# A change to a kernel

A Trainium2 kernel in raw Bass. Each change is traced through the code before it is run; then its result is given, and at the end why.

## The inputs

From the reference program:

~~~python
kernel_name = 'mk_conv_attn_hybrid_d2_conv_nchw128_r4_524494'
~~~

The reference program's inputs, by name, type and shape:

~~~text
x: float32 [8, 32, 16, 16]
L0_conv_w_off: float32 [18, 32, 3, 3]
L0_conv_b_off: float32 [18]
L0_conv_w_dcn: float32 [32, 32, 3, 3]
L1_attn_v_matrix: float32 [4, 8, 1, 32, 32]
L1_attn_q_matrix: float32 [4, 8, 1, 32, 32]
L1_ffn_gate_w: float32 [16, 32]
L1_ffn_gate_b: float32 [16]
L1_ffn_weight1: float32 [16, 33, 128]
L1_ffn_weight2: float32 [16, 129, 32]
~~~

## The kernel

This version passes the check below. Parts that the changes do not touch are left out, as marked.

~~~python
from contextlib import ExitStack
import numpy as np
import concourse.bass as bass
from concourse import mybir
F32 = mybir.dt.float32
ACT = mybir.ActivationFunctionType
ALU = mybir.AluOpType
AX = mybir.AxisListType
B, C, H, W = 8, 32, 16, 16
T = H * W
TAPS, KS = 9, 3
LAYERS, HEADS = 4, 8
E, HID, TOPK = 16, 128, 8
GN_EPS = LN_EPS = 1e-5
P = 128
GB = P // C
G = B // GB
PAIRS = GB // 2
BR = 4
BLOCKS = H // BR
BP = BR * W
UNITS = PAIRS * BLOCKS
WR = P // W
# ... lines 24 to 26 left out
OC = 2 * TAPS
RING = 3
def constants():
# ... lines 30 to 42 left out
    y = row_in_block[:, None, None] + BR * np.arange(BLOCKS)[None, :, None] + (k // KS - 1)[None, None]
    t["dy_local"] = y[..., None] - (np.array(LOCAL_ROWS)[None, :, None, None] + np.arange(WR))
    t["dy_dense"] = y[..., None] - np.arange(H)
    t["layer_identity"] = (ch[:, None] == np.arange(C))
    t["image_expert"] = np.repeat(img[:, None] == np.arange(GB), E, axis=1)
    t["spread"] = (ch[:, None] == ch[None, :])
# ... lines 49 to 59 stand in the diff
    with ExitStack() as ctx:
        def sb(name, shape):
            return ctx.enter_context(nc.sbuf_tensor(name, shape, F32))
        def sem(name):
            return ctx.enter_context(nc.semaphore(name))
        table = sb("table", [P, all_w])
        at = {}
# ... lines 67 to 70 left out
        ident = at["identity"]
        same_image3 = at["same_image"].rearrange("p (b c) -> p b c", b=GB)
        x_in = [sb(f"x_in{g}", [P, T]) for g in range(G)]
        w_off = sb("w_off", [P, TAPS, GB * OC])
        b_off = sb("b_off", [P, 1])
        w_k47 = sb("w_k47", [P, 2, C])
        w_k8 = sb("w_k8", [P, P])
        q_t = sb("q_t", [P, LAYERS, HEADS * C])
        v_t = sb("v_t", [P, LAYERS, HEADS, C])
        gate_w = sb("gate_w", [P, GB * E])
        gate_b = sb("gate_b", [P, 1])
        w1 = sb("w1", [P, E // 4, HID])
        b1 = sb("b1", [E, HID])
        w2 = sb("w2", [P, E, C])
        b2 = sb("b2", [P, C])
        gn_stats = sb("gn_stats", [P, G, 6])
        gn_mv = sb("gn_mv", [P, G, 2])
        gn_r = sb("gn_r", [P, G, 5])
        gn_pad = [sb(f"gn_pad{g}", [P, H + 2, W + 2]) for g in range(G)]
# ... lines 90 to 98 stand in the diff
        samp8 = sb("samp8", [P, T])
        x1 = [sb(f"x1_{g}", [P, T]) for g in range(G)]
        ln_c = [sb(f"ln_c{g}", [P, T]) for g in range(G)]
        ln_sq = [sb(f"ln_sq{g}", [P, T]) for g in range(G)]
        ln_s = [sb(f"ln_s{g}", [P, 2, 7, 2 * GB]) for g in range(G)]
        z_t = [[sb(f"z_t{n}_{g}", [P, 2, P]) for g in range(G)] for n in range(2)]
        z = [[sb(f"z{n}_{g}", [P, T]) for g in range(G)] for n in range(2)]
        gram = [sb(f"gram{g}", [P, P]) for g in range(G)]
        qg = [sb(f"qg{g}", [P, HEADS * C]) for g in range(G)]
        step = [sb(f"step{g}", [P, C]) for g in range(G)]
        step_d = [sb(f"step_d{g}", [P, P]) for g in range(G)]
        ga_m = [sb(f"ga_m{g}", [P, 2, C]) for g in range(G)]
        map_d = [sb(f"map_d{g}", [P, P]) for g in range(G)]
        x2 = [sb(f"x2_{g}", [P, T]) for g in range(G)]
        logit = sb("logit", [P, T])
# ... lines 114 to 119 left out
        route = sb("route", [P, T])
        route_t = sb("route_t", [P, 2, P])
# ... lines 122 to 127 left out
        ex_d = sb("ex_d", [P, GB, C])
        y = [sb(f"y{g}", [P, T]) for g in range(G)]
        bank = [ctx.enter_context(nc.psum_tensor(f"bank{i}", [P, 512], F32)) for i in range(8)]
        ring = bank[:RING]
# ... lines 132 to 162 stand in the diff
            sp.dma_start(table[:, :first_w], ap["table"][:, :first_w]).then_inc(s["tab0_in"], 16)
            sp.dma_start(x_in[1][:], ap["x"][1]).then_inc(s["x1_in"], 16)
            sp.dma_start(table[:, first_w:], ap["table"][:, first_w:]).then_inc(s["tab1_in"], 16)
            sp.dma_start(w_k47[:], ap["w_k47"]).then_inc(s["wk_in"], 16)
            sp.dma_start(w_k8[:], ap["w_k8"]).then_inc(s["wk_in"], 16)
            sp.dma_start(q_t[:], ap["q_t"]).then_inc(s["qv_in"], 16)
            sp.dma_start(v_t[:], ap["v_t"]).then_inc(s["qv_in"], 16)
            sp.dma_start(gate_w[:], ap["gate_w"]).then_inc(s["ffn_in"], 16)
            sp.dma_start(gate_b[:], ap["gate_b"]).then_inc(s["ffn_in"], 16)
# ... lines 172 to 181 left out
        def _(pool):
            for g in range(G):
                pool.memset(gn_pad[g][:], 0.0).then_inc(s["pad_set"], 1)
        @block.vector
        def _(dve):
            count = [0]
            def link(ins):
                count[0] += 1
                ins.then_inc(s["dve"], 1)
                dve.wait_ge(s["dve"], count[0])
            def newton(r, v, tmp, final, signal):
                link(dve.scalar_tensor_tensor(out=tmp, in0=r, scalar=-0.5, in1=r, op0=ALU.mult, op1=ALU.mult))
                link(dve.tensor_tensor(tmp, tmp, v, ALU.mult))
                ins = dve.scalar_tensor_tensor(out=final, in0=tmp, scalar=1.5, in1=r, op0=ALU.add, op1=ALU.mult)
                link(ins) if signal is None else ins.then_inc(signal, 1)
            def group_norm(g):
                dve.wait_ge(s["x0_in"] if g == 0 else s["x1_in"], 16)
                link(dve.bn_stats(gn_stats[:, g, :], x_in[g][:]))
                link(dve.bn_aggr(gn_mv[:, g, :], gn_stats[:, g, :]))
                r = gn_r
                dve.tensor_scalar(r[:, g, 0:1], gn_mv[:, g, 1:2], GN_EPS, None, ALU.add).then_inc(s["gn_var"], 1)
                dve.wait_ge(s["gn_var"], g + 1)
                dve.wait_ge(s["gn_std"], g + 1)
                link(dve.reciprocal(r[:, g, 2:3], r[:, g, 1:2]))
                newton(r[:, g, 2:3], r[:, g, 0:1], r[:, g, 3:4], r[:, g, 4:5], None)
                dve.wait_ge(s["pad_set"], g + 1)
                dve.tensor_scalar(gn_pad[g][:, 1:H + 1, 1:W + 1], x_in[g][:].rearrange("p (h w) -> p h w", h=H),
                                  gn_mv[:, g, 0:1], r[:, g, 4:5], ALU.subtract, ALU.mult).then_inc(s["gn_done"], 1)
                dve.tensor_scalar(gn[g][:], x_in[g][:], gn_mv[:, g, 0:1], r[:, g, 4:5], ALU.subtract,
# ... lines 211 to 253 stand in the diff
                for i in range(2):
                    dve.tensor_copy(samp[:, i].rearrange("p k t -> p (k t)"), smp_ps[i][:]).then_inc(s["smp_done"], 1)
# ... lines 256 to 273 stand in the diff
                newton(st[:, 4, :], st[:, 2, :], st[:, 5, :], st[:, 6, :], None)
                dve.wait_ge(s["ln_c"], i + 1)
                dve.tensor_tensor(seg(z_t[n][g][:].rearrange("p h q -> p (h q)")), seg(ln_c[g][:]),
                                  st[:, 6, :].unsqueeze(2).broadcast_to([P, 2 * GB, C]),
                                  ALU.mult).then_inc(s["zt_done"], 1)
            def spread_diag(out, compact, signal):
                dve.tensor_tensor(out.rearrange("p (b c) -> p b c", b=GB),
                                  compact.unsqueeze(1).broadcast_to([P, GB, C]), same_image3,
# ... lines 282 to 311 stand in the diff
                dve.wait_ge(s["top_done"], 1)
                dve.tensor_scalar(neg_max[:], top[:, 0:1], -1.0, None, ALU.mult).then_inc(s["top_done"], 1)
                link(dve.match_replace(logit_r[:], top[:], logit[:], -3.0e38))
                link(dve.tensor_tensor(chosen[:], logit[:], logit_r[:], ALU.not_equal))
                dve.wait_ge(s["prob_done"], 1)
                link(dve.reciprocal(prob_s[:, 1:2], prob_s[:, 0:1]))
# ... lines 318 to 324 stand in the diff
                                  ALU.mult).then_inc(s["pl_done"], 1)
                dve.wait_ge(s["sp_mm"], 1)
                dve.tensor_tensor(pool_e[:].rearrange("p i (j r) -> p (i j) r", r=4),
                                  bank[1][:, 0:P].rearrange("p (n r) -> p n r", r=4),
                                  at["quarter"].unsqueeze(1).broadcast_to([P, P // 4, 4]),
                                  ALU.mult).then_inc(s["sp_done"], 1)
# ... lines 331 to 335 left out
                dve.tensor_tensor(ex_d[:], ex_b[:].unsqueeze(1).broadcast_to([P, GB, C]),
                                  at["own_image"].unsqueeze(2).broadcast_to([P, GB, C]),
                                  ALU.mult).then_inc(s["ex_done"], 1)
                for g in range(G):
                    dve.wait_ge(s["y_mm"], g + 1)
                    dve.tensor_tensor(y[g][:], bank[4 + g][:, 0:T], x2[g][:], ALU.add).then_inc(s["y_done"], 1)
            for g in range(G):
# ... lines 343 to 363 stand in the diff
        def _(act):
            act.dma_start(w_off[:], ap["w_off"]).then_inc(s["woff_in"], 16)
            act.dma_start(b_off[:], ap["b_off"]).then_inc(s["woff_in"], 16)
            def group_norm(g):
                act.wait_ge(s["gn_var"], g + 1)
                act.activation(gn_r[:, g, 1:2], gn_r[:, g, 0:1], ACT.Sqrt).then_inc(s["gn_std"], 1)
            def offsets(g):
# ... lines 371 to 431 stand in the diff
                           accum_out=prob_s[:, 0:1]).then_inc(s["prob_done"], 1)
            act.wait_ge(s["hid_mm"], 1)
            act.activation(hid[:], bank[2][:, 0:P], ACT.Gelu).then_inc(s["hid_done"], 1)
        @block.tensor
        def _(pe):
            def offsets(g):
# ... lines 438 to 503 stand in the diff
                        mm = pe.matmul(s8_ps[b * C:(b + 1) * C, j * BP:(j + 1) * BP], lhs, w[:, j, TAPS - 1, h, i, :],
# ... lines 505 to 516 stand in the diff
                    for k in range(2):
# ... lines 518 to 586 stand in the diff
                    for h in range(2):
                        mm = pe.matmul(bank[0][:, g * GB * E:(g + 1) * GB * E], z_t[1][g][:, h, :],
                                       route_t[:, h, g * GB * E:(g + 1) * GB * E], start=(h == 0), stop=(h == 1))
                mm.then_inc(s["pl_mm"], 1)
# ... lines 591 to 593 left out
                pe.matmul(bank[2][:, 0:P], b1[:], at["expert_columns"][0:E, :], start=True, stop=False,
                          skip_group_check=True)
                pe.wait_ge(s["sp_done"], 1)
                for j in range(E // 4):
                    mm = pe.matmul(bank[2][:, 0:P].rearrange("p (i e) -> p i e", e=E)[:, :, 4 * j:4 * j + 4],
                                   w1[:, j, :], pool_e[:, :, 4 * j:4 * j + 4], start=False, stop=(j == E // 4 - 1),
                                   skip_group_check=True)
                mm.then_inc(s["hid_mm"], 1)
# ... lines 602 to 604 left out
                pe.wait_ge(s["ex_done"], 1)
                for g in range(G):
                    r = slice(g * GB * E, (g + 1) * GB * E)
                    pe.matmul(bank[4 + g][:, 0:T], ex_d[r].rearrange("p b o -> p (b o)"), route[r, :], start=True,
# ... lines 609 to 631 stand in the diff
    import concourse.bacc as bacc
    from concourse.bass_utils import run_bass_kernel_spmd
    f = np.float32
# ... lines 635 to 652 left out
    a["q_t"] = np.tile(q, (GB, 1, 1))
    v = np.asarray(L1_attn_v_matrix)[:, :, 0].transpose(3, 0, 1, 2)
    a["v_t"] = np.tile(v, (GB, 1, 1, 1))
# ... lines 656 to 659 left out
    a["gate_b"] = np.tile(np.asarray(L1_ffn_gate_b), B).reshape(P, 1)
# ... lines 661 to 671 left out
~~~

## The check

Each version is built for the chip and then run in the instruction-level simulator with its race detector on. The run must end, and the outputs must be finite and agree with the reference within bounds. A version can fail by a data race, a semaphore race, a deadlock, NaN or inf, wrong values, a read of memory that it has not written, or a refusal by the build. The simulator fills memory that was never written with NaN and refuses most reads of bytes that still belong to an earlier tile.

## Change 1, to the kernel above

~~~diff
--- before.py
+++ after.py
@@ -49,11 +49,12 @@
     t["quarter"] = (img[:, None] == np.arange(GB))
     t["own_expert"] = (p % E)[:, None] == np.arange(E)
     t["own_image"] = (p // E % GB)[:, None] == np.arange(GB)
+    t["ones"] = np.ones((P, 1))
     t["expert_columns"] = np.zeros((P, P))
     t["expert_columns"][:E] = np.arange(E)[:, None] == (p % E)[None]
     return {n: np.ascontiguousarray(a.reshape(P, -1).astype(np.float32)) for n, a in t.items()}
 FIRST = ("identity", "pick_offsets")
-def build(nc, ap, modes=("dense", "dense")):
+def build(nc, ap):
     consts = constants()
     first_w = sum(consts[n].shape[1] for n in FIRST)
     all_w = sum(a.shape[1] for a in consts.values())
@@ -90,9 +91,12 @@
         gn = [sb(f"gn{g}", [P, T]) for g in range(G)]
         gn_t = [sb(f"gn_t{g}", [P, NW, P]) for g in range(G)]
         off = [sb(f"off{g}", [GB * OC, T]) for g in range(G)]
-        off_t = [sb(f"off_t{g}", [P, UNITS, TAPS, 2]) for g in range(G)]
-        hat_y = sb("hat_y", [P, 2, BLOCKS * TAPS * H])
-        hat_x = sb("hat_x", [P, 2, BLOCKS * TAPS * W])
+        off_t = sb("off_t", [P, G, UNITS * TAPS, 2])
+        near = sb("near", [P, G * UNITS * TAPS])
+        near_n = sb("near_n", [P, 1])
+        is_near = ctx.enter_context(nc.sbuf_tensor("is_near", [1, 1], mybir.dt.int32))
+        hat_y = sb("hat_y", [P, G, UNITS * TAPS * H])
+        hat_x = sb("hat_x", [P, G, UNITS * TAPS * W])
         hats = sb("hats", [P, 2, TAPS * T])
         wts = sb("wts", [P, 2, BLOCKS * TAPS * 2 * P])
         samp = sb("samp", [P, 2, 2, T])
@@ -132,31 +136,30 @@
         smp_ps = [bank[3], bank[4]]
         s8_ps = bank[5]
         conv_ps = bank[6]
-        misc = bank[7]
+        post = [bank[7], bank[6]]
+        z_ps = [bank[5], bank[4]]
         s = {n: sem(n) for n in (
             "x0_in", "x1_in", "tab0_in", "tab1_in", "woff_in", "wk_in", "qv_in", "ffn_in",
             "pad_set", "gn_var", "gn_std", "gn_done", "off_mm", "off_done", "gnt_mm", "gnt_done",
-            "offt_mm", "offt_done", "dist", "absd", "hat", "prod", "evac", "smp_mm", "smp_done", "co_mm", "tr_bank",
+            "offt_mm", "offt_done", "dist_x", "abs_x", "hat_x", "dist_y", "abs_y", "hat_y", "near_n", "near_mm", "near_done", "prod", "evac", "smp_mm", "smp_done", "co_mm", "tr_bank",
             "s8_done", "conv_mm", "x1_done",
             "ln_tr", "ln_c", "ln_sq", "ln_var", "ln_std", "zt_done", "z_tr", "z_done",
             "gram_mm", "gram_done", "qg_mm", "qg_done", "st_mm", "st_done", "std_done",
-            "ga_mm", "ga_done", "gm_mm", "gm_done", "map_mm", "map_done", "att_mm", "x2_done",
+            "ga_mm", "ga_done", "gm_mm", "m_done", "map_mm", "map_done", "att_mm", "x2_done",
             "lg_mm", "lg_done", "top_done", "prob_done", "route_done", "rt_mm", "rt_done",
             "pl_mm", "pl_done", "sp_mm", "sp_done", "hid_mm", "hid_done", "ex_mm", "ex_done",
             "y_mm", "y_done", "out_done", "dve", "act")}
         block = ctx.enter_context(nc.Block())
+        def each(stage, *args):
+            for g in range(G):
+                stage(*args, g)
         def windows(mode, j):
             return (j,) if mode == "local" else (0, NW - 1)
-        def wcount(g):
-            return len(windows(modes[g], 0))
-        def bank0(g, pr):
-            per = TAPS * BLOCKS // 4
-            return sum(per * PAIRS * wcount(i) for i in range(g)) + per * wcount(g) * pr
-        def banks_upto(g, pr, j):
-            n = TAPS * wcount(g) * (j + 1)
-            return bank0(g, pr) + -(-n // 4)
-        def unit(u):
-            return u // UNITS, u // BLOCKS % PAIRS, u % BLOCKS
+        def banks(mode, n, j):
+            nw = len(windows(mode, 0))
+            return n * TAPS * nw * BLOCKS // 4 + -(-TAPS * nw * (j + 1) // 4)
+        PN = G * PAIRS
+        U = PN * BLOCKS
         @block.sync
         def _(sp):
             sp.dma_start(x_in[0][:], ap["x"][0]).then_inc(s["x0_in"], 16)
@@ -211,43 +214,53 @@
                                   ALU.mult).then_inc(s["gn_done"], 1)
             def offsets(g):
                 dve.wait_ge(s["offt_mm"], g + 1)
-                dve.tensor_copy(off_t[g][:].rearrange("p u k a -> p (u k a)"),
-                                misc[:, 0:UNITS * OC]).then_inc(s["offt_done"], 1)
+                dve.tensor_copy(off_t[:, g].rearrange("p u a -> p (u a)"),
+                                bank[4 + g][:, 0:UNITS * OC]).then_inc(s["offt_done"], 1)
                 dve.wait_ge(s["offt_done"], g + 1)
-            def distances(g, pr):
-                n, rows = g * PAIRS + pr, WR if modes[g] == "local" else H
-                if n == 0:
+            def columns(g):
+                if g == 0:
                     dve.wait_ge(s["tab1_in"], 16)
-                if n >= 2:
-                    dve.wait_ge(s["prod"], BLOCKS * (n - 1))
-                o = off_t[g][:, pr * BLOCKS:(pr + 1) * BLOCKS]
-                ty = at["dy_local" if modes[g] == "local" else "dy_dense"]
                 dve.tensor_tensor(
-                    hat_y[:, n % 2, 0:BLOCKS * TAPS * rows].rearrange("p (u q) -> p u q", q=rows),
-                    ty.rearrange("p (u q) -> p u q", q=rows),
-                    o[:, :, :, 0].rearrange("p j k -> p (j k)").unsqueeze(2).broadcast_to([P, BLOCKS * TAPS, rows]),
-                    ALU.add).then_inc(s["dist"], 1)
+                    hat_x[:, g].rearrange("p (u n) -> p u n", u=UNITS).rearrange("p u (k q) -> p u k q", k=TAPS),
+                    at["dx_base"].rearrange("p (k q) -> p k q", k=TAPS).unsqueeze(1)
+                    .broadcast_to([P, UNITS, TAPS, W]),
+                    off_t[:, g, :, 1].rearrange("p (u k) -> p u k", k=TAPS).unsqueeze(3)
+                    .broadcast_to([P, UNITS, TAPS, W]),
+                    ALU.add).then_inc(s["dist_x"], 1)
+            def count_near():
+                o = off_t[:].rearrange("p g u a -> p (g u) a")[:, :, 0]
+                link(dve.tensor_tensor(near[:], o, o, ALU.mult))
+                dve.tensor_scalar(near[:], near[:], 1.0, 0.0, ALU.is_le, ALU.add,
+                                  accum_out=near_n[:]).then_inc(s["near_n"], 1)
+            def decide():
+                dve.wait_ge(s["near_mm"], 1)
+                dve.tensor_scalar(is_near[:], bank[0][0:1, 0:1], float(P * G * UNITS * TAPS), None,
+                                  ALU.is_ge).then_inc(s["near_done"], 1)
+            def rows(mode, g):
+                nr = WR if mode == "local" else H
                 dve.tensor_tensor(
-                    hat_x[:, n % 2].rearrange("p (j k q) -> p j k q", j=BLOCKS, k=TAPS),
-                    at["dx_base"].rearrange("p (k q) -> p k q", k=TAPS).unsqueeze(1)
-                    .broadcast_to([P, BLOCKS, TAPS, W]),
-                    o[:, :, :, 1].unsqueeze(3).broadcast_to([P, BLOCKS, TAPS, W]),
-                    ALU.add).then_inc(s["dist"], 1)
-            def product(g, pr, j):
-                n, rows = g * PAIRS + pr, WR if modes[g] == "local" else H
-                u = n * BLOCKS + j
-                if j == 0:
-                    dve.wait_ge(s["hat"], 2 * (n + 1))
+                    hat_y[:, g, 0:UNITS * TAPS * nr].rearrange("p (r n) -> p r n", r=PAIRS)
+                    .rearrange("p r (u q) -> p r u q", q=nr),
+                    at["dy_" + mode].rearrange("p (u q) -> p u q", q=nr).unsqueeze(1)
+                    .broadcast_to([P, PAIRS, BLOCKS * TAPS, nr]),
+                    off_t[:, g, :, 0].rearrange("p (r u) -> p r u", r=PAIRS).unsqueeze(3)
+                    .broadcast_to([P, PAIRS, BLOCKS * TAPS, nr]),
+                    ALU.add).then_inc(s["dist_y"], 1)
+            def product(mode, u):
+                nr, g, v = WR if mode == "local" else H, u // UNITS, u % UNITS
+                if v == 0:
+                    dve.wait_ge(s["hat_x"], g + 1)
+                    dve.wait_ge(s["hat_y"], g + 1)
                 if u >= 2:
-                    dve.wait_ge(s["tr_bank"], banks_upto(*unit(u - 2)))
-                hy = hat_y[:, n % 2, j * TAPS * rows:(j + 1) * TAPS * rows].rearrange("p (k q) -> p k q", k=TAPS)
-                hx = hat_x[:, n % 2, j * TAPS * W:(j + 1) * TAPS * W].rearrange("p (k q) -> p k q", k=TAPS)
+                    dve.wait_ge(s["tr_bank"], banks(mode, (u - 2) // BLOCKS, (u - 2) % BLOCKS))
+                hy = hat_y[:, g, v * TAPS * nr:(v + 1) * TAPS * nr].rearrange("p (k q) -> p k q", k=TAPS)
+                hx = hat_x[:, g, v * TAPS * W:(v + 1) * TAPS * W].rearrange("p (k q) -> p k q", k=TAPS)
                 dve.tensor_tensor(
-                    hats[:, u % 2, 0:TAPS * rows * W].rearrange("p (k r q) -> p k r q", k=TAPS, q=W),
-                    hy.unsqueeze(3).broadcast_to([P, TAPS, rows, W]),
-                    hx.unsqueeze(2).broadcast_to([P, TAPS, rows, W]), ALU.mult).then_inc(s["prod"], 1)
-            def sampled(g, pr):
-                n = g * PAIRS + pr
+                    hats[:, u % 2, 0:TAPS * nr * W].rearrange("p (k m) -> p k m", k=TAPS)
+                    .rearrange("p k (r q) -> p k r q", q=W),
+                    hy.unsqueeze(3).broadcast_to([P, TAPS, nr, W]),
+                    hx.unsqueeze(2).broadcast_to([P, TAPS, nr, W]), ALU.mult).then_inc(s["prod"], 1)
+            def sampled(n):
                 dve.wait_ge(s["smp_mm"], n + 1)
                 if n >= 1:
                     dve.wait_ge(s["conv_mm"], 2 * n)
@@ -256,18 +269,37 @@
             def x1_sum(g):
                 dve.wait_ge(s["co_mm"], g + 1)
                 dve.tensor_tensor(x1[g][:], conv_ps[:, 0:T], x_in[g][:], ALU.add).then_inc(s["x1_done"], 1)
-            def layer_norm(n, g):
-                i = 2 * g + n
-                st = ln_s[g][:, n]
-                seg = lambda a: a.rearrange("p (s c) -> p s c", c=C)
+            def convolve(mode):
+                rows(mode, 0)
+                rows(mode, 1)
+                for u in range(U):
+                    product(mode, u)
+                    n, j = divmod(u, BLOCKS)
+                    if j == 1 and n >= 1:
+                        sampled(n - 1)
+                    if j == 2 and n >= 1 and n % PAIRS == 0:
+                        x1_sum(n // PAIRS - 1)
+                sampled(PN - 1)
+                x1_sum(G - 1)
+            seg = lambda a: a.rearrange("p (s c) -> p s c", c=C)
+            def layer_norm(n):
+                each(ln_center, n)
+                each(ln_variance, n)
+                each(ln_scale, n)
+            def ln_center(n, g):
+                i, st = n * G + g, ln_s[g][:, n]
                 dve.wait_ge(s["ln_tr"], i + 1)
-                link(dve.tensor_reduce(st[:, 0, :], seg(misc[:, 0:T]), AX.X, ALU.add))
+                link(dve.tensor_reduce(st[:, 0, :], seg(post[g][:, 0:T]), AX.X, ALU.add))
                 dve.scalar_tensor_tensor(out=seg(ln_c[g][:]), in0=st[:, 0, :].unsqueeze(2).broadcast_to([P, 2 * GB, C]),
-                                         scalar=-1.0 / C, in1=seg(misc[:, 0:T]), op0=ALU.mult,
+                                         scalar=-1.0 / C, in1=seg(post[g][:, 0:T]), op0=ALU.mult,
                                          op1=ALU.add).then_inc(s["ln_c"], 1)
+            def ln_variance(n, g):
+                i, st = n * G + g, ln_s[g][:, n]
                 dve.wait_ge(s["ln_sq"], i + 1)
                 link(dve.tensor_reduce(st[:, 1, :], seg(ln_sq[g][:]), AX.X, ALU.add))
                 dve.tensor_scalar(st[:, 2, :], st[:, 1, :], 1.0 / C, LN_EPS, ALU.mult, ALU.add).then_inc(s["ln_var"], 1)
+            def ln_scale(n, g):
+                i, st = n * G + g, ln_s[g][:, n]
                 dve.wait_ge(s["ln_var"], i + 1)
                 dve.wait_ge(s["ln_std"], i + 1)
                 link(dve.reciprocal(st[:, 4, :], st[:, 3, :]))
@@ -282,30 +314,35 @@
                                   ALU.mult).then_inc(signal, 1)
             def gram_start(g):
                 dve.wait_ge(s["gram_mm"], g + 1)
-                dve.tensor_tensor(gram[g][:], misc[:, 0:P], at["same_image"], ALU.mult).then_inc(s["gram_done"], 1)
-                dve.wait_ge(s["gram_done"], (LAYERS * g) + 1)
-            def chain_layer(g, l):
-                n = g * LAYERS + l
+                dve.tensor_tensor(gram[g][:], post[g][:, 0:P], at["same_image"], ALU.mult).then_inc(s["gram_done"], 1)
+            def chain_step(l, g):
+                n = l * G + g
+                dve.wait_ge(s["gram_done"], n + 1)
                 dve.wait_ge(s["st_mm"], n + 1)
-                dve.scalar_tensor_tensor(out=step[g][:], in0=misc[:, 256:256 + C], scalar=1.0 / (T * HEADS),
+                dve.scalar_tensor_tensor(out=step[g][:], in0=post[g][:, 256:256 + C], scalar=1.0 / (T * HEADS),
                                          in1=at["layer_identity"], op0=ALU.mult, op1=ALU.add).then_inc(s["st_done"], 1)
                 dve.wait_ge(s["st_done"], n + 1)
                 if l < LAYERS - 1:
                     spread_diag(step_d[g][:], step[g][:], s["std_done"])
-                    dve.wait_ge(s["ga_mm"], g * (LAYERS - 1) + l + 1)
-                    dve.tensor_copy(ga_m[g][:, 0], misc[:, 288:288 + C]).then_inc(s["ga_done"], 1)
-                    dve.wait_ge(s["gm_mm"], g * (LAYERS - 1) + l + 1)
-                    if l < LAYERS - 2:
-                        link(dve.tensor_copy(ga_m[g][:, 1], misc[:, 320 + C:320 + 2 * C]))
-                    else:
-                        spread_diag(map_d[g][:], misc[:, 320 + C:320 + 2 * C], s["gm_done"])
-                    spread_diag(gram[g][:], misc[:, 320:320 + C], s["gram_done"])
+            def chain_gram(l, g):
+                n = l * G + g
+                if l < LAYERS - 1:
+                    dve.wait_ge(s["ga_mm"], n + 1)
+                    dve.tensor_copy(ga_m[g][:, 0], post[g][:, 288:288 + C]).then_inc(s["ga_done"], 1)
                 else:
                     dve.wait_ge(s["map_mm"], g + 1)
-                    spread_diag(map_d[g][:], misc[:, 288:288 + C], s["map_done"])
+                    spread_diag(map_d[g][:], post[g][:, 288:288 + C], s["map_done"])
+            def chain_next(l, g):
+                n = l * G + g
+                dve.wait_ge(s["gm_mm"], n + 1)
+                spread_diag(gram[g][:], post[g][:, 320:320 + C], s["gram_done"])
+                if l < LAYERS - 2:
+                    dve.tensor_copy(ga_m[g][:, 1], post[g][:, 320 + C:320 + 2 * C]).then_inc(s["m_done"], 1)
+                else:
+                    spread_diag(map_d[g][:], post[g][:, 320 + C:320 + 2 * C], s["m_done"])
             def x2_sum(g):
                 dve.wait_ge(s["att_mm"], g + 1)
-                dve.tensor_tensor(x2[g][:], misc[:, 0:T], x1[g][:], ALU.add).then_inc(s["x2_done"], 1)
+                dve.tensor_tensor(x2[g][:], post[g][:, 0:T], x1[g][:], ALU.add).then_inc(s["x2_done"], 1)
             def experts():
                 dve.wait_ge(s["lg_done"], 1)
                 dve.max(top[:], logit[:]).then_inc(s["top_done"], 1)
@@ -318,7 +355,7 @@
                 dve.scalar_tensor_tensor(out=route[:], in0=prob[:], scalar=prob_s[:, 1:2], in1=chosen[:],
                                          op0=ALU.mult, op1=ALU.mult).then_inc(s["route_done"], 1)
                 dve.wait_ge(s["rt_mm"], 1)
-                dve.tensor_copy(route_t[:].rearrange("p h q -> p (h q)"), misc[:, 0:2 * P]).then_inc(s["rt_done"], 1)
+                dve.tensor_copy(route_t[:].rearrange("p h q -> p (h q)"), bank[7][:, 0:2 * P]).then_inc(s["rt_done"], 1)
                 dve.wait_ge(s["pl_mm"], 1)
                 dve.tensor_tensor(pool_d[:], bank[0][:, 0:P].rearrange("p (g q) -> p g q", g=G),
                                   at["image_expert"].unsqueeze(1).broadcast_to([P, G, GB * E]),
@@ -343,21 +380,24 @@
                 group_norm(g)
             for g in range(G):
                 offsets(g)
-                distances(g, 0)
-                for pr in range(PAIRS):
-                    if pr + 1 < PAIRS:
-                        distances(g, pr + 1)
-                    for j in range(BLOCKS):
-                        product(g, pr, j)
-                    sampled(g, pr)
-                x1_sum(g)
-            for g in range(G):
-                layer_norm(0, g)
-                gram_start(g)
-                for l in range(LAYERS):
-                    chain_layer(g, l)
-                x2_sum(g)
-                layer_norm(1, g)
+                columns(g)
+            count_near()
+            decide()
+            dve.wait_ge(s["near_done"], 1)
+            near_flag = dve.value_load(is_near[0:1, 0:1], min_val=0, max_val=1)
+            with dve.If(near_flag):
+                convolve("local")
+            with dve.Else():
+                convolve("dense")
+            layer_norm(0)
+            each(gram_start)
+            for l in range(LAYERS):
+                each(chain_step, l)
+                each(chain_gram, l)
+                if l < LAYERS - 1:
+                    each(chain_next, l)
+            each(x2_sum)
+            layer_norm(1)
             dve.wait_ge(s["ffn_in"], FFN_IN)
             experts()
         @block.scalar
@@ -371,61 +411,70 @@
                 act.wait_ge(s["off_mm"], g + 1)
                 if g == 0:
                     act.wait_ge(s["woff_in"], 32)
-                act.activation(off[g][:], misc[0:GB * OC, 0:T], ACT.Identity,
+                act.activation(off[g][:], bank[g][0:GB * OC, 0:T], ACT.Identity,
                                bias=b_off[0:GB * OC, 0:1]).then_inc(s["off_done"], 1)
                 act.wait_ge(s["gnt_mm"], g + 1)
-                act.copy(gn_t[g][:].rearrange("p w q -> p (w q)"), conv_ps[:]).then_inc(s["gnt_done"], 1)
-            def hat(g, pr):
-                n, rows = g * PAIRS + pr, WR if modes[g] == "local" else H
-                for a, (buf, size) in enumerate(((hat_y, BLOCKS * TAPS * rows), (hat_x, BLOCKS * TAPS * W))):
-                    d = buf[:, n % 2, 0:size]
-                    act.wait_ge(s["dist"], 2 * n + a + 1)
-                    act.activation(d, d, ACT.Abs).then_inc(s["absd"], 1)
-                    act.wait_ge(s["absd"], 2 * n + a + 1)
-                    act.activation(d, d, ACT.Relu, bias=1.0, scale=-1.0).then_inc(s["hat"], 1)
-            def evacuate(g, pr, i0, i1):
-                n = g * PAIRS + pr
-                for i in range(i0, i1):
-                    f = bank0(g, pr) + i
-                    act.wait_ge(s["tr_bank"], f + 1)
-                    act.copy(wts[:, n % 2, 512 * i:512 * i + 512], ring[f % RING][:]).then_inc(s["evac"], 1)
-            def s8(g):
+                act.copy(gn_t[g][:].rearrange("p w q -> p (w q)"), bank[2 + g][:]).then_inc(s["gnt_done"], 1)
+            def hat(buf, size, g, dist, absd, done):
+                d = buf[:, g, 0:size]
+                act.wait_ge(s[dist], g + 1)
+                act.activation(d, d, ACT.Abs).then_inc(s[absd], 1)
+                act.wait_ge(s[absd], g + 1)
+                act.activation(d, d, ACT.Relu, bias=1.0, scale=-1.0).then_inc(s[done], 1)
+            def samp8_copy(g):
                 act.wait_ge(s["smp_mm"], (g + 1) * PAIRS)
                 if g >= 1:
                     act.wait_ge(s["co_mm"], g)
                 act.copy(samp8[:], s8_ps[:, 0:T]).then_inc(s["s8_done"], 1)
-            def layer_norm(n, g):
-                i = 2 * g + n
-                act.wait_ge(s["ln_c"], i + 1)
-                act.activation(ln_sq[g][:], ln_c[g][:], ACT.Square).then_inc(s["ln_sq"], 1)
-                act.wait_ge(s["ln_var"], i + 1)
-                act.activation(ln_s[g][:, n, 3, :], ln_s[g][:, n, 2, :], ACT.Sqrt).then_inc(s["ln_std"], 1)
-                act.wait_ge(s["z_tr"], i + 1)
-                act.copy(z[n][g][:], bank[5][:, 0:T]).then_inc(s["z_done"], 1)
-            for g in range(G):
-                group_norm(g)
-            for g in range(G):
-                offsets(g)
-                per = TAPS * BLOCKS * wcount(g) // 4
-                hat(g, 0)
-                for pr in range(PAIRS):
-                    if pr + 1 < PAIRS:
-                        hat(g, pr + 1)
-                    n = g * PAIRS + pr
+            def convolve(mode):
+                nr, nw = (WR, 1) if mode == "local" else (H, 2)
+                for g in range(G):
+                    hat(hat_y, UNITS * TAPS * nr, g, "dist_y", "abs_y", "hat_y")
+                per = TAPS * BLOCKS * nw // 4
+                for n in range(PN):
                     if n >= 2:
                         act.wait_ge(s["smp_mm"], n - 1)
-                    evacuate(g, pr, 0, per)
-                s8(g)
-            for g in range(G):
-                layer_norm(0, g)
-                for l in range(LAYERS):
-                    n = g * LAYERS + l
-                    act.wait_ge(s["qg_mm"], n + 1)
-                    act.copy(qg[g][:], misc[:, 0:HEADS * C]).then_inc(s["qg_done"], 1)
-                layer_norm(1, g)
+                    for i in range(per):
+                        if n >= 1 and n % PAIRS == 0 and i == TAPS * nw // 4:
+                            samp8_copy(n // PAIRS - 1)
+                        f = n * per + i
+                        act.wait_ge(s["tr_bank"], f + 1)
+                        act.copy(wts[:, n % 2, 512 * i:512 * i + 512], ring[f % RING][:]).then_inc(s["evac"], 1)
+                samp8_copy(G - 1)
+            def ln_square(n, g):
+                act.wait_ge(s["ln_c"], n * G + g + 1)
+                act.activation(ln_sq[g][:], ln_c[g][:], ACT.Square).then_inc(s["ln_sq"], 1)
+            def ln_root(n, g):
+                act.wait_ge(s["ln_var"], n * G + g + 1)
+                act.activation(ln_s[g][:, n, 3, :], ln_s[g][:, n, 2, :], ACT.Sqrt).then_inc(s["ln_std"], 1)
+            def z_copy(n, g):
+                act.wait_ge(s["z_tr"], n * G + g + 1)
+                act.copy(z[n][g][:], z_ps[g][:, 0:T]).then_inc(s["z_done"], 1)
+            def qg_copy(l, g):
+                act.wait_ge(s["qg_mm"], l * G + g + 1)
+                act.copy(qg[g][:], post[g][:, 0:HEADS * C]).then_inc(s["qg_done"], 1)
+            for g in range(G):
+                group_norm(g)
+            for g in range(G):
+                offsets(g)
+                hat(hat_x, UNITS * TAPS * W, g, "dist_x", "abs_x", "hat_x")
+            act.wait_ge(s["near_done"], 1)
+            near_flag = act.value_load(is_near[0:1, 0:1], min_val=0, max_val=1)
+            with act.If(near_flag):
+                convolve("local")
+            with act.Else():
+                convolve("dense")
+            each(ln_square, 0)
+            each(ln_root, 0)
+            each(z_copy, 0)
+            for l in range(LAYERS):
+                each(qg_copy, l)
+            each(ln_square, 1)
+            each(ln_root, 1)
+            each(z_copy, 1)
             act.wait_ge(s["ffn_in"], FFN_IN)
             act.wait_ge(s["lg_mm"], 1)
-            act.activation(logit[:], misc[:, 0:T], ACT.Identity, bias=gate_b[:, 0:1]).then_inc(s["lg_done"], 1)
+            act.activation(logit[:], bank[7][:, 0:T], ACT.Identity, bias=gate_b[:, 0:1]).then_inc(s["lg_done"], 1)
             act.wait_ge(s["lg_done"], 1)
             act.wait_ge(s["top_done"], 2)
             act.activation(prob[:], logit[:], ACT.Exp, bias=neg_max[:, 0:1],
@@ -438,66 +487,66 @@
                 pe.wait_ge(s["gn_done"], 2 * g + 1)
                 if g == 0:
                     pe.wait_ge(s["woff_in"], 32)
-                    pe.wait_ge(s["tab0_in"], 16)
-                else:
-                    pe.wait_ge(s["offt_done"], g)
                 for t in range(TAPS):
                     dy, dx = divmod(t, KS)
-                    mm = pe.matmul(misc[0:GB * OC, 0:T], w_off[:, t, :], gn_pad[g][:, dy:dy + H, dx:dx + W],
+                    mm = pe.matmul(bank[g][0:GB * OC, 0:T], w_off[:, t, :], gn_pad[g][:, dy:dy + H, dx:dx + W],
                                    start=(t == 0), stop=(t == TAPS - 1))
                 mm.then_inc(s["off_mm"], 1)
-                if g:
-                    pe.wait_ge(s["x1_done"], g)
+            def windows_t(g):
                 pe.wait_ge(s["gn_done"], 2 * g + 2)
+                if g == 0:
+                    pe.wait_ge(s["tab0_in"], 16)
                 for w, r in enumerate(LOCAL_ROWS):
-                    mm = pe.transpose(conv_ps[:, w * P:(w + 1) * P], gn[g][:, r * W:(r + WR) * W], ident)
+                    mm = pe.transpose(bank[2 + g][:, w * P:(w + 1) * P], gn[g][:, r * W:(r + WR) * W], ident)
                 mm.then_inc(s["gnt_mm"], 1)
+            def offsets_t(g):
                 pe.wait_ge(s["off_done"], g + 1)
-                for pr in range(PAIRS):
-                    for j in range(BLOCKS):
-                        u = pr * BLOCKS + j
-                        for i in range(2):
-                            mm = pe.matmul(misc[i * BP:(i + 1) * BP, u * OC:(u + 1) * OC],
-                                           off[g][:, j * BP:(j + 1) * BP],
-                                           at["pick_offsets"][0:GB * OC, (2 * pr + i) * OC:(2 * pr + i + 1) * OC],
-                                           start=True, stop=True)
+                for v in range(UNITS):
+                    pr, j = divmod(v, BLOCKS)
+                    for i in range(2):
+                        mm = pe.matmul(bank[4 + g][i * BP:(i + 1) * BP, v * OC:(v + 1) * OC],
+                                       off[g][:, j * BP:(j + 1) * BP],
+                                       at["pick_offsets"][0:GB * OC, (2 * pr + i) * OC:(2 * pr + i + 1) * OC],
+                                       start=True, stop=True)
                 mm.then_inc(s["offt_mm"], 1)
-            def transposes(g, pr, j):
-                nw = wcount(g)
-                u = (g * PAIRS + pr) * BLOCKS + j
+            def count_near():
+                pe.wait_ge(s["tab1_in"], 16)
+                pe.wait_ge(s["off_done"], G)
+                pe.wait_ge(s["near_n"], 1)
+                pe.matmul(bank[0][0:1, 0:1], near_n[:], at["ones"], start=True, stop=True).then_inc(s["near_mm"], 1)
+            def transposes(mode, u):
+                n, j = divmod(u, BLOCKS)
+                nw = len(windows(mode, 0))
+                per = TAPS * BLOCKS * nw // 4
                 pe.wait_ge(s["prod"], u + 1)
                 for i in range(TAPS * nw):
                     slot = j * TAPS * nw + i
-                    f = bank0(g, pr) + slot // 4
+                    f = n * per + slot // 4
                     if slot % 4 == 0 and f >= RING:
                         pe.wait_ge(s["evac"], f - RING + 1)
-                    t, h = divmod(i, nw)
                     mm = pe.transpose(ring[f % RING][:, (slot % 4) * P:(slot % 4 + 1) * P],
-                                      hats[:, u % 2, (t * nw + h) * P:(t * nw + h + 1) * P], ident)
+                                      hats[:, u % 2, i * P:(i + 1) * P], ident)
                     if slot % 4 == 3:
                         mm.then_inc(s["tr_bank"], 1)
-            def sample(g, pr, j):
-                nw = wcount(g)
-                n = g * PAIRS + pr
-                if j == 0:
-                    if n == 0:
-                        pass
-                    else:
-                        pe.wait_ge(s["smp_done"], 2 * n)
-                    if pr == 0:
-                        pe.wait_ge(s["gnt_done"], g + 1)
-                        if g:
-                            pe.wait_ge(s["s8_done"], g)
-                pe.wait_ge(s["evac"], banks_upto(g, pr, j))
-                w = wts[:, n % 2, 0:BLOCKS * TAPS * nw * P].rearrange(
-                    "q (j k h i p) -> q j k h i p", j=BLOCKS, k=TAPS, h=nw, i=2)
-                mm = None
+            def sample(mode, u):
+                n, j = divmod(u, BLOCKS)
+                g, pr = divmod(n, PAIRS)
+                nw = len(windows(mode, 0))
+                if j == 0 and n:
+                    pe.wait_ge(s["smp_done"], 2 * n)
+                if j == 0 and pr == 0:
+                    pe.wait_ge(s["gnt_done"], g + 1)
+                    if g:
+                        pe.wait_ge(s["s8_done"], g)
+                pe.wait_ge(s["evac"], banks(mode, n, j))
+                w = wts[:, n % 2, 0:BLOCKS * TAPS * nw * P].rearrange("q (j k m) -> q j k m", j=BLOCKS, k=TAPS)
+                w = w.rearrange("q j k (h i p) -> q j k h i p", h=nw, i=2)
                 for i in range(2):
                     b = 2 * pr + i
-                    for h, win in enumerate(windows(modes[g], j)):
+                    for h, win in enumerate(windows(mode, j)):
                         lhs = gn_t[g][:, win, b * C:(b + 1) * C]
                         for jj in range(4):
-                            mm = pe.matmul(
+                            pe.matmul(
                                 smp_ps[i][jj * C:(jj + 1) * C, :].rearrange("p (k t) -> p k t", k=2)[:, :, j * BP:(j + 1) * BP],
                                 lhs, w[:, j, jj:TAPS - 1:4, h, i, :], start=(h == 0), stop=(h == nw - 1),
                                 tile_position=(0, jj * C))
@@ -505,12 +554,12 @@
                                        start=(h == 0), stop=(h == nw - 1), tile_position=(0, b * C))
                 if j == BLOCKS - 1:
                     mm.then_inc(s["smp_mm"], 1)
-            def contract(g, pr):
-                n = g * PAIRS + pr
+            def contract(n):
+                g, pr = divmod(n, PAIRS)
                 if n == 0:
                     pe.wait_ge(s["wk_in"], 32)
-                if pr == 0:
-                    pe.wait_ge(s["gnt_done"], g + 1)
+                if pr == 0 and g:
+                    pe.wait_ge(s["x1_done"], g)
                 pe.wait_ge(s["smp_done"], 2 * (n + 1))
                 for i in range(2):
                     b = 2 * pr + i
@@ -518,69 +567,80 @@
                         mm = pe.matmul(conv_ps[b * C:(b + 1) * C, 0:T], w_k47[:, k, :], samp[:, i, k, :],
                                        start=(k == 0), stop=False, tile_position=(0, b * C), skip_group_check=True)
                     mm.then_inc(s["conv_mm"], 1)
-            def contract8(g):
-                pe.wait_ge(s["s8_done"], g + 1)
-                pe.matmul(conv_ps[:, 0:T], w_k8[:], samp8[:], start=False, stop=True,
-                          skip_group_check=True).then_inc(s["co_mm"], 1)
-            def layer_norm(n, g, src, done):
-                i = 2 * g + n
+                if pr == PAIRS - 1:
+                    pe.wait_ge(s["s8_done"], g + 1)
+                    pe.matmul(conv_ps[:, 0:T], w_k8[:], samp8[:], start=False, stop=True,
+                              skip_group_check=True).then_inc(s["co_mm"], 1)
+            def convolve(mode):
+                for u in range(U):
+                    transposes(mode, u)
+                    if u >= BLOCKS and u % BLOCKS == 1:
+                        contract(u // BLOCKS - 1)
+                    if u:
+                        sample(mode, u - 1)
+                sample(mode, U - 1)
+                contract(PN - 1)
+            def ln_tokens(n, g):
+                src, done = ((x1, "x1_done"), (x2, "x2_done"))[n]
                 pe.wait_ge(s[done], g + 1)
                 for h in range(2):
-                    mm = pe.transpose(misc[:, h * P:(h + 1) * P], src[g][:, h * P:(h + 1) * P], ident)
+                    mm = pe.transpose(post[g][:, h * P:(h + 1) * P], src[g][:, h * P:(h + 1) * P], ident)
                 mm.then_inc(s["ln_tr"], 1)
             def z_back(n, g):
-                i = 2 * g + n
-                pe.wait_ge(s["zt_done"], i + 1)
-                if i >= 1:
-                    pe.wait_ge(s["z_done"], i)
+                pe.wait_ge(s["zt_done"], n * G + g + 1)
                 for h in range(2):
-                    mm = pe.transpose(bank[5][:, h * P:(h + 1) * P], z_t[n][g][:, h, :], ident)
+                    mm = pe.transpose(z_ps[g][:, h * P:(h + 1) * P], z_t[n][g][:, h, :], ident)
                 mm.then_inc(s["z_tr"], 1)
             def gram_start(g):
-                pe.wait_ge(s["zt_done"], 2 * g + 1)
+                pe.wait_ge(s["zt_done"], g + 1)
                 for h in range(2):
-                    mm = pe.matmul(misc[:, 0:P], z_t[0][g][:, h, :], z_t[0][g][:, h, :], start=(h == 0), stop=(h == 1))
+                    mm = pe.matmul(post[g][:, 0:P], z_t[0][g][:, h, :], z_t[0][g][:, h, :], start=(h == 0), stop=(h == 1))
                 mm.then_inc(s["gram_mm"], 1)
-            def chain_layer(g, l):
-                n = g * LAYERS + l
-                pe.wait_ge(s["gram_done"], n + 1)
-                if n == 0:
-                    pe.wait_ge(s["qv_in"], 32)
-                pe.matmul(misc[:, 0:HEADS * C], gram[g][:], q_t[:, l, :], start=True, stop=True).then_inc(s["qg_mm"], 1)
-                pe.wait_ge(s["qg_done"], n + 1)
+            def chain_heads(l, g):
+                pe.wait_ge(s["gram_done"], l * G + g + 1)
+                pe.matmul(post[g][:, 0:HEADS * C], gram[g][:], q_t[:, l, :], start=True, stop=True).then_inc(s["qg_mm"], 1)
+            def chain_step(l, g):
+                pe.wait_ge(s["qg_done"], l * G + g + 1)
                 for h in range(HEADS):
                     for b in range(GB):
                         r = slice(b * C, (b + 1) * C)
-                        mm = pe.matmul(misc[r, 256:256 + C], qg[g][r, h * C:(h + 1) * C], v_t[r, l, h, :],
+                        mm = pe.matmul(post[g][r, 256:256 + C], qg[g][r, h * C:(h + 1) * C], v_t[r, l, h, :],
                                        start=(h == 0), stop=(h == HEADS - 1), tile_position=(b * C, b * C),
                                        skip_group_check=True)
                 mm.then_inc(s["st_mm"], 1)
+            def chain_gram(l, g):
+                n = l * G + g
                 pe.wait_ge(s["st_done"], n + 1)
                 if l < LAYERS - 1:
-                    m = g * (LAYERS - 1) + l
-                    pe.matmul(misc[:, 288:288 + C], gram[g][:], step[g][:], start=True, stop=True).then_inc(s["ga_mm"], 1)
-                    pe.wait_ge(s["std_done"], m + 1)
-                    pe.wait_ge(s["ga_done"], m + 1)
-                    pe.matmul(misc[:, 320:320 + C], step_d[g][:], ga_m[g][:, 0], start=True, stop=True)
-                    mt = at["layer_identity"] if l == 0 else ga_m[g][:, 1]
-                    pe.matmul(misc[:, 320 + C:320 + 2 * C], step_d[g][:], mt, start=True,
-                              stop=True).then_inc(s["gm_mm"], 1)
+                    pe.matmul(post[g][:, 288:288 + C], gram[g][:], step[g][:], start=True,
+                              stop=True).then_inc(s["ga_mm"], 1)
                 else:
-                    pe.wait_ge(s["gm_done"], g + 1)
-                    pe.matmul(misc[:, 288:288 + C], map_d[g][:], step[g][:], start=True, stop=True).then_inc(s["map_mm"], 1)
+                    pe.wait_ge(s["m_done"], n - G + 1)
+                    pe.matmul(post[g][:, 288:288 + C], map_d[g][:], step[g][:], start=True,
+                              stop=True).then_inc(s["map_mm"], 1)
+            def chain_next(l, g):
+                n = l * G + g
+                if l:
+                    pe.wait_ge(s["m_done"], n - G + 1)
+                pe.wait_ge(s["std_done"], n + 1)
+                pe.wait_ge(s["ga_done"], n + 1)
+                mt = at["layer_identity"] if l == 0 else ga_m[g][:, 1]
+                pe.matmul(post[g][:, 320 + C:320 + 2 * C], step_d[g][:], mt, start=True, stop=True)
+                pe.matmul(post[g][:, 320:320 + C], step_d[g][:], ga_m[g][:, 0], start=True,
+                          stop=True).then_inc(s["gm_mm"], 1)
             def attend(g):
                 pe.wait_ge(s["map_done"], g + 1)
-                pe.wait_ge(s["z_done"], 2 * g + 1)
-                pe.matmul(misc[:, 0:T], map_d[g][:], z[0][g][:], start=True, stop=True).then_inc(s["att_mm"], 1)
+                pe.wait_ge(s["z_done"], g + 1)
+                pe.matmul(post[g][:, 0:T], map_d[g][:], z[0][g][:], start=True, stop=True).then_inc(s["att_mm"], 1)
             def experts():
                 pe.wait_ge(s["ffn_in"], FFN_IN)
                 pe.wait_ge(s["z_done"], 2 * G)
                 for g in range(G):
-                    mm = pe.matmul(misc[g * GB * E:(g + 1) * GB * E, 0:T], gate_w[:], z[1][g][:], start=True, stop=True)
+                    mm = pe.matmul(bank[7][g * GB * E:(g + 1) * GB * E, 0:T], gate_w[:], z[1][g][:], start=True, stop=True)
                 mm.then_inc(s["lg_mm"], 1)
                 pe.wait_ge(s["route_done"], 1)
                 for h in range(2):
-                    mm = pe.transpose(misc[:, h * P:(h + 1) * P], route[:, h * P:(h + 1) * P], ident)
+                    mm = pe.transpose(bank[7][:, h * P:(h + 1) * P], route[:, h * P:(h + 1) * P], ident)
                 mm.then_inc(s["rt_mm"], 1)
                 pe.wait_ge(s["rt_done"], 1)
                 for g in range(G):
@@ -609,23 +669,29 @@
                               stop=True).then_inc(s["y_mm"], 1)
             for g in range(G):
                 offsets(g)
-                for pr in range(PAIRS):
-                    for j in range(BLOCKS):
-                        transposes(g, pr, j)
-                        if j:
-                            sample(g, pr, j - 1)
-                    sample(g, pr, BLOCKS - 1)
-                    contract(g, pr)
-                contract8(g)
-            for g in range(G):
-                layer_norm(0, g, x1, "x1_done")
-                gram_start(g)
-                z_back(0, g)
-                for l in range(LAYERS):
-                    chain_layer(g, l)
-                attend(g)
-                layer_norm(1, g, x2, "x2_done")
-                z_back(1, g)
+                windows_t(g)
+            for g in range(G):
+                offsets_t(g)
+            count_near()
+            pe.wait_ge(s["near_done"], 1)
+            near_flag = pe.value_load(is_near[0:1, 0:1], min_val=0, max_val=1)
+            with pe.If(near_flag):
+                convolve("local")
+            with pe.Else():
+                convolve("dense")
+            pe.wait_ge(s["qv_in"], 32)
+            each(ln_tokens, 0)
+            each(gram_start)
+            each(z_back, 0)
+            for l in range(LAYERS):
+                each(chain_heads, l)
+                each(chain_step, l)
+                each(chain_gram, l)
+                if l < LAYERS - 1:
+                    each(chain_next, l)
+            each(attend)
+            each(ln_tokens, 1)
+            each(z_back, 1)
             experts()
 def kernel(x, L0_conv_w_off, L0_conv_b_off, L0_conv_w_dcn, L1_attn_v_matrix, L1_attn_q_matrix,
            L1_ffn_gate_w, L1_ffn_gate_b, L1_ffn_weight1, L1_ffn_weight2):
~~~

### Trace

1. Hunks in order.
- Constants: `ones` [P,1] goes into the table between `own_image` and `expert_columns`; `modes` is dropped.
- Buffers: `off_t` becomes one [P,G,72,2] tensor; `near`, `near_n`, `is_near` (int32 [1,1]) are new; `hat_y`, `hat_x` are held per g with UNITS=8.
- Banks: `misc` goes; `post=[bank7,bank6]` and `z_ps=[bank5,bank4]` are new; the offset stage uses banks 0/1, 2/3, 4/5.
- Semaphores: `dist_x`…`hat_y`, `near_*`, `m_done` are new; `gm_done` goes.
- DVE, ACT, PE: `If`/`Else` on a loaded flag; layer norm and chain interleave g.

2. Sizes. P=128, C=32, GB=4, G=2, PAIRS=2, BLOCKS=4, UNITS=8, WR=8, TAPS=9, T=256. SBUF growth: hat_y from 2·4·9·16·4=4608 B to 2·8·9·16·4=9216 B, hat_x the same, near 576 B, so about 9.8 KB. Large holdings: wts 2·4·9·2·128·4=73,728 B; hats 2·2304·4=18,432 B; q_t and v_t 4 KB each; w_off 9·72·4=2592 B. The rest are buffers of 1 KB or so, some eighty of them. The total depends on omitted table and buffer lines but stays well below 208 KiB by the visible ones (about 190 KB at the outside).

3. Offset stage on PE. `offsets(0)` writes bank0, `windows_t(0)` bank2, then bank1, bank3. `offsets_t(g)` writes bank4+g after `off_done >= g+1`. All targets are fresh. Table wait: `tab0_in` is taken in `windows_t(0)`, before the `ident` and `pick_offsets` uses. `bank[4+g][:,0:144]` is read by DVE after `offt_mm >= g+1`. If this increment precedes completion of the other group's writes, banks differ, so nothing collides. ACT reads bank[g][0:72] after `off_mm`, and bank[2+g] after `gnt_mm`.

4. Count. `link(near = o*o)`, with o = [P,16,... ]: `off_t[:].rearrange("p g u a -> p (g u) a")[:, :, 0]` merges strides 144 and 2 over 72, legal, giving [P,144]. `near` is [P, 2·8·9=144]. In-place tensor_scalar with `is_le` 1.0, then `ALU.add` 0.0, `accum_out=near_n`. The reduce operation follows op1=add, so the sum is the count. Both copies of `off_t` are waited on through `offt_done >= g+1`. PE waits `near_n`, `tab1_in`, `off_done >= G`, then writes bank0[0:1,0:1]. Prior bank0 reader is ACT's off activation of g=0, finished by `off_done`. Operands: near_n [128,1], ones [128,1], out [1,1]. The sum is at most 128·144=18432, exact in fp32.

5. `decide`: DVE reads PSUM [0:1,0:1], writes int32 through `is_ge`, value 1 or 0. `near_done` is incremented once; three engines wait >= 1. Their `value_load` reads the SBUF word after that. PE must read SBUF by its sequencer; the range 0..1 holds. Is the test correct? Local windows: LOCAL_ROWS windows of 8 rows for 4-row blocks; tap at ±1 with offset within ±1 spans rows y-2..y+2+. Block j=0 rows 0..3 reach -2..5, block 3 reaches 10..17; block 1 rows 4..7 reach 2..9, exactly 8 rows; block 2 rows 8..11 reach 6..13. Local windows then need four starts, and `windows("local", j)` returns j, with NW=4 (`conv_ps[:]` of 512 filled by 4·128). Dense uses windows 0 and 3, starts presumably 0 and 8. At |offset|=1 the hat's second corner has weight 0, so `<= 1` is enough.

6. Ring in the branch. PE writes ring banks 0..2 for f<3 without an `evac` wait. Bank0 was last read by DVE's `decide`, and PE waits `near_done`. Bank1 was read by ACT's off activation for g=1: `off_done >= 2` in `count_near` closes it. Bank2 was read by ACT's `act.copy(gn_t[0] ..., bank[2])`. When is it ordered against PE's f=2 write? ACT order: off(0), gnt(0) copy, hat_x(0), off(1), gnt(1). `off_done >= 2` comes after the gnt(0) copy on ACT's in-order queue, and moreover hat(0)'s `act.wait_ge(dist_x)` does not wait on the copy itself. PE waits `prod >= 1` before the first transposes; `prod` follows `hat_x`, which follows ACT's later ops. The page on PSUM calls the ScalarE queue strict FIFO, and the Trainium skill's VectorE page warns that same-engine order alone does not make a dependent read safe; whether the race detector takes completions on ACT as ordered is the question. The old code had the same shape of dependence? There `conv_ps` was covered by `gnt_done`. Here f=2 (slots 8..11) in dense or local is reached in u=0 or u=0/1.

7. Can another wait close bank2? PE's waits before that write: `woff_in`, `tab0_in`, `tab1_in`, `gn_done`, `off_done` 2, `near_n`, `near_done`, `prod` 1. None names `gnt_done`; `sample` waits `gnt_done >= g+1` only after `transposes(1)`. Local: u=0 covers slots 0..8, slot 8 is f=2, before any sample. An increment by a later ACT instruction, `off_done` for g=1, fires at that instruction's completion. FIFO engine execution has the copy retire earlier: a strict FIFO datapath completes in order, and the self-waits on ACT (`absd` before Relu) are for visibility of writes, while this is a PSUM read followed by another engine's write. The read side is finished when a later instruction completes in a FIFO pipeline. `x_in`-style reuse in untouched code leans on the same: `hid` copies and `pl_mm`'s write of bank0.8. Correction to step 7: no rule about reuse in hidden lines is needed. A wait on ACT's later `off_done` increment implies the earlier copy has left the FIFO engine, so bank2 is covered. Likewise bank3 (the gnt(1) copy) is covered by the `evac` wait in `sample`, and banks 4 and 5 (DVE copies) by `prod`.

9. Branch progress, local: per=9. `samp8_copy(0)` sits at n=2, i=2, after evac 20, and needs `smp_mm >= 2`. PE at u=8 runs slots 0..8; f=20 needs evac 18; then `sample(7)` needs evac 18 and gives smp_mm=2. Dense: f up to 40 needs evac 38, while ACT has made 40. No cycle. At u=9, `contract(1)` needs smp_done 4, which DVE gives after product(9), and s8_done 1. `x1_sum(0)` follows product(10), which needs tr_bank 21, reached in transposes(9). At u=13, `contract(2)` waits x1_done 1. Last: sample(15), contract(3), x1_sum(1). All are fed. `link` is never called inside a branch, so `count` stays equal on both paths.

10. Chain, first trip. Initial `gram_done`=2. Each group's whole chain lives in one bank: columns 0:256 heads, 256 step, 288 gram·step, 320:352 new gram, 352:384 new map. For l=0, g=0, PE sends `gm_mm`=1. DVE's `chain_next(0,0)` then issues
`spread_diag(gram[g][:], post[g][:, 320:320 + C], s["gram_done"])` → gram_done=3, and after it
`dve.tensor_copy(ga_m[g][:, 1], post[g][:, 320 + C:320 + 2 * C]).then_inc(s["m_done"], 1)`.
Before the change, the map read came first and the `gram_done` read last.

11. What holds PE's next write to bank7? After `chain_next(0,1)`, which needs only std_done 2 and ga_done 2, both earlier on DVE, comes `chain_heads(1,0)`: `pe.wait_ge(s["gram_done"], l * G + g + 1)` = 3, then a matmul into `post[0][:, 0:HEADS * C]`. gram_done=3 fires when the gram spread ends, just as DVE starts reading columns 352:384 of bank7. `m_done` is waited on only in the later `chain_next(1,0)` or `chain_gram(3,g)`. Does other PE work delay it? Only `chain_next(0,1)`'s matmuls, with no ordering force. The same holds for g=1 on bank6, and for l=2's map spread.

12. Bytes are disjoint, but the bank and all four quadrants are shared. The Trainium skill's PSUM page states that a TensorE write and a VectorE read of one bank × quadrant at once collide even at disjoint columns, and that ordering must be by bank. So this pair is an unordered bank conflict.

13. Remaining places. `z_ps` banks 5 and 4: last readers are settled by x1_done. `attend` writes post after map_done, the last DVE read. `lg_mm` writes bank7 after z_done 4; the x2 and LN reads precede it. Banks 4 and 5 for y come after z_done 4. Data for `ga_m[:,1]` is guarded by m_done.

14. Weighing: values and progress look sound, and the branch is consistent on three engines. The one opening is the map read of `post[g]` left behind `gram_done` while `chain_heads` writes that bank. The forecast is a PSUM bank conflict reported as a race; the remaining doubt is that the overlap is judged only by bytes.

Verdict before the run: it fails with a data race (chance of passing: 27 in 100).

### Result

The version failed with a data race.

~~~text
PsumBankConflict: PSUM bank conflict (core 0): PE WRITE(bank7) and the earlier DVE READ(bank7) both use PSUM bank 7, partitions 0-31, and nothing orders them: the earlier instruction is DVE instruction #81 and engine PE is only synchronized with DVE instructions through #80.
Prior Instruction I-313 : DVE TensorCopy out=[dt.float32@ga_m0_set+32:[[64, 128], [1, 32]]] in=[dt.float32@bank7_set+352:[[512, 128], [1, 32]]]  update:S[m_done]++1
Current Instruction I-2107 :  PE Matmult wait:S[gram_done]>=3 out=[dt.float32@bank7_set:[[512, 128], [1, 256]]] in=[dt.float32@q_t_set+256:[[1024, 128], [1, 256]], dt.float32@gram0_set:[[128, 128], [1, 128]]] start_tensor_calc=True stop_tensor_calc=True tile_size=(128, 128) tile_position=(0, 0)  update:S[qg_mm]++1
~~~

## Trying a fix

Steps 10 to 12 found it: DVE #81, the `ga_m0` copy with `m_done`, reads bank7 from column 352, while PE's `gram_done>=3` covers DVE only through #80. The gram spread must signal last, which also covers bank6 and the `map_d` spread.

~~~diff
--- before.py
+++ after.py
@@ -336,9 +336,9 @@
                 n = l * G + g
                 dve.wait_ge(s["gm_mm"], n + 1)
-                spread_diag(gram[g][:], post[g][:, 320:320 + C], s["gram_done"])
                 if l < LAYERS - 2:
                     dve.tensor_copy(ga_m[g][:, 1], post[g][:, 320 + C:320 + 2 * C]).then_inc(s["m_done"], 1)
                 else:
                     spread_diag(map_d[g][:], post[g][:, 320 + C:320 + 2 * C], s["m_done"])
+                spread_diag(gram[g][:], post[g][:, 320:320 + C], s["gram_done"])
             def x2_sum(g):
                 dve.wait_ge(s["att_mm"], g + 1)
~~~

With the gram spread last, `gram_done` covers both reads of `post[g]` before `chain_heads` writes that bank. Both PE products precede `gm_mm`, so either read order has its data. No count changes: `m_done` still reaches 6 and `gram_done` 8, and no wait is added, so no cycle arises. The buffers are the same size. The remaining risk is a later fault, in the second layer norm or the experts, that the stop at the second layer hid. Chance of passing: 91 in 100.

The patched version passed the check.

The run confirms that with the gram spread last no bank conflict is left on the branch taken and that the values hold through the experts. The patch cures the fault: `chain_heads` of layers 1 to 3 now starts after the map read too. It gives up only the overlap of that read with the heads matmul, an overlap that one bank does not allow. The change's interleaving stays. The try's "must signal last" is too strict: a wait in `chain_heads` for the `m_done` count of the layer before would order the same pair. The patched version was not run on a chip.

## Why change 1 failed

The rule is that two engines on one bank and 32-partition quadrant must be ordered, whatever the columns. It comes from the Trainium skill's PSUM page and from the message.

Before the change the map read came first, so the signal of the gram spread, the last reader, released PE.

A chip is exposed too. If the accesses overlap, that page gives `PSUM_COLLISION`, status 1004, and mostly wrong data for the reader.

The trace in hindsight. The forecast was right. Steps 10 to 12 decided it; steps 10 and 12 hold.

Step 4 "o = [P,16,... ]" is false: `o` is [P,144].

Step 7 says that "`hid` copies and `pl_mm`'s write of bank0" lean on ACT's queue order. The printed lines do not bear it out: `sample` waits on `evac` for ACT's ring reads of bank 0, and `hid` reads bank[2], which no printed line writes afterwards.

Step 11 "only in the later `chain_next(1,0)` or `chain_gram(3,g)`" is false: `chain_next(1, 1)` and `chain_next(2, g)` wait on `m_done` too, still after `chain_heads(1, 0)`.

Step 2's "The rest are buffers of 1 KB or so" is false: `samp` takes 4 KB per partition and each `gn_t` 2 KB. Its total rested on left-out lines and a rough bound, and step 5's window starts on the unseen `LOCAL_ROWS`. The result settles the doubt in step 14: the check judges by bank. The patched version keeps the offset stage and branches, so the space also stands at the build and the branch taken in the simulator.

To carry over. When accesses to one PSUM bank are reordered, check that the waits before another engine's next access to the same bank and quadrant cover the last of them, even where the columns are disjoint.
